# A change to a kernel

A Trainium2 kernel in Tile. Each change is traced through the code before it is run; then its result is given, and at the end why.

## The inputs

From the reference program:

~~~python
kernel_name = 'mk_seq_preln_d2_jaxref_r8_7569d6'
~~~

The reference program's inputs, by name, type and shape:

~~~text
L0_attn_x: float32 [4, 512, 256]
L0_attn_slope_rate: float32 [16, 1, 1]
L0_attn_W_qkvu: float32 [1024, 256]
L0_attn_W_out: float32 [256, 256]
L0_ffn_SU_ug: float32 [256]
L0_ffn_SU_dp: float32 [1024]
L0_ffn_Wscale_ug: float32 [2048]
L0_ffn_Wscale_dp: float32 [256]
L0_ffn_W_up: float32 [1024, 256]
L0_ffn_W_gate: float32 [1024, 256]
L0_ffn_W_down: float32 [256, 1024]
L1_attn_Wq: float32 [256, 256]
L1_attn_Wk: float32 [64, 256]
L1_attn_Wv: float32 [64, 256]
L1_attn_Wo: float32 [256, 256]
L1_ffn_ln_w: float32 [256]
L1_ffn_ff_ln_w: float32 [256]
L1_ffn_wq: float32 [256, 2048]
L1_ffn_wk: float32 [256, 512]
L1_ffn_wv: float32 [256, 512]
L1_ffn_wo: float32 [2048, 256]
L1_ffn_wg: float32 [256, 16]
L1_ffn_w1: float32 [16, 256, 256]
L1_ffn_w3: float32 [16, 256, 256]
L1_ffn_w2: float32 [16, 256, 256]
~~~

## The kernel

This version passes the check below. Parts that the changes do not touch are left out, as marked.

~~~python
from contextlib import ExitStack
import numpy as np
import concourse.bass as bass
import concourse.tile as tile
from concourse import mybir
from concourse._compat import with_exitstack
from concourse.masks import make_identity
F32 = mybir.dt.float32
I32 = mybir.dt.int32
AF = mybir.ActivationFunctionType
ALU = mybir.AluOpType
AX = mybir.AxisListType
P = 128
B = 4
S = 512
D = 256
NT = S // P
# ... lines 18 to 21 left out
TOP_K = 4
NEXP = 16
CAP = B * S
NSLOT = B * S * TOP_K // P + NEXP - 1
NFIRST = ((B - 1) * S * TOP_K - NEXP * (P - 1) + P - 1) // P
ROW = 288
# ... lines 28 to 94 left out
):
# ... lines 96 to 102 left out
    def open_psum(stack, name):
        pool_of["ps"] = stack.enter_context(
            tc.tile_pool(name=name, bufs=2, space=bass.MemoryType.PSUM)
# ... lines 106 to 144 left out
    def transposed_pair(dst, col, srcs, scale=None):
        pt = psum1("pt").rearrange("p (c n) -> p c n", c=KC)
        for i, src in enumerate(srcs):
            for c in range(KC):
                nc.tensor.transpose(
                    pt[:, c, i * P : (i + 1) * P], src[:, c * P : (c + 1) * P], ident
                )
        if scale is None:
# ... lines 153 to 178 left out
    def layernorm(b, pool, tag, bufs):
# ... lines 180 to 185 left out
        tiles = []
        for t in range(NT):
# ... lines 188 to 192 left out
            tiles.append(xn)
        return tiles
    def layernorm_T(b):
        tiles = layernorm(b, common, "xn", 6)
# ... lines 197 to 207 left out
    def project_tok(dst, srcT, tok, w, cols, chunks=None):
        chunks = list(range(w.shape[1])) if chunks is None else chunks
# ... lines 210 to 216 left out
    with ExitStack() as l0:
        wp = l0.enter_context(tc.tile_pool(name="w_l0", bufs=1))
        cst0 = wp.tile([P, C_L0], F32, tag="cst0", name="cst0")
        c_l0.append(cst0)
# ... lines 221 to 247 left out
        with ExitStack() as a0:
# ... lines 249 to 251 left out
            ps0 = a0.enter_context(
                tc.tile_pool(name="ps_a0", bufs=1, space=bass.MemoryType.PSUM)
# ... lines 254 to 266 left out
            xns, xnTs, kss, q2s, qds, vzs, uTs, ouTs, ssqs, invs, sms, pos, kds, sqs = (
                {} for _ in range(14)
# ... lines 269 to 285 left out
            def normal_T(b, half):
# ... lines 287 to 289 left out
                for i in range(2):
                    xn = xns.pop(b * NT + 2 * half + i)
# ... lines 292 to 329 left out
            def token_values(b, half):
# ... lines 331 to 335 left out
                for i in range(2):
# ... lines 337 to 339 left out
                    src = pv[:, i, :].rearrange("p (r e d) -> p r e d", e=2, d=16)
                    dst = vz.rearrange("p (r e) d -> p r e d", e=2)
                    for eo in range(2):
                        nc.scalar.copy(
                            dst[:, :, eo, 16 * eo : 16 * eo + 16], src[:, :, eo, :]
# ... lines 345 to 357 left out
            def scores(b, t):
# ... lines 359 to 361 left out
                for m in range(2):
                    for r in range(4):
                        rows = slice(32 * r, 32 * r + 32)
                        nc.tensor.matmul(
                            ss[r][:, m], lhsT=kss[b][rows, m, tok(t)],
                            rhs=q2s[b][rows, m, :, tok(t)], start=True, stop=True,
# ... lines 368 to 386 left out
            def next_state(b, t):
                pkv = bank("pkv")
                flat = vzs[b, t].rearrange("p h d -> p (h d)")
                for m in range(2):
                    vs = flat[:, m * 256 : (m + 1) * 256].rearrange(
                        "p (r x d) -> p r x d", x=4, d=16
                    )[:, :, 0:4:3, :]
                    nc.tensor.matmul(
# ... lines 395 to 397 left out
                        lhsT=kds[b, t][:, m * P : (m + 1) * P], rhs=vs,
# ... lines 399 to 412 left out
            def weigh0(b, t):
                po = ps0.tile([P, 512], F32, tag="po", name="po0")
                pos = po[:, :D].rearrange("p (m q) -> p m q", m=2)
                sm = sms.pop((b, t))
# ... lines 417 to 443 left out
            def square_sum(b, t):
                pq = bank("pssq")
                nc.tensor.matmul(
                    pq[:, 0:1], lhsT=sqs.pop((b, t)), rhs=ones0, start=True, stop=True
# ... lines 448 to 501 left out
            for n in range(B * NT):
# ... lines 503 to 507 left out
                elif b + 1 < B:
# ... lines 509 to 531 left out
        with ExitStack() as f0:
# ... lines 533 to 549 left out
            src, dst = wtmp, wdn
            for h in (1, 2, 4):
                sv, dv = (
                    w.rearrange("p (n two h) d -> p n two h d", two=2, h=h)
                    for w in (src, dst)
# ... lines 555 to 560 left out
                src, dst = dst, src
            wde = wp.tile([P, 8, D], F32, tag="wde", name="wde")
            for a in range(0, 8, 2):
                ph = psum1("phd").rearrange("p (i d) -> p i d", i=2)
                nc.tensor.matmul(
                    ph, lhsT=C("hpos"), rhs=src[:, a : a + 2, :], start=True, stop=True
# ... lines 567 to 604 left out
    wp4 = w4.enter_context(tc.tile_pool(name="w_a2", bufs=1))
# ... lines 606 to 618 left out
        wqs[i] = wp4.tile([P, KC, 2 * P], F32, tag="wq4", bufs=3, name="wq4")
# ... lines 620 to 624 left out
    dram = ctx.enter_context(
        tc.tile_pool(name="dram", bufs=1, space=bass.MemoryType.DRAM)
    )
    xs = dram.tile([NEXP * CAP, ROW], F32, tag="xs", name="xs")
    accs = [
        dram.tile([B * S + P, D], F32, tag=f"acc{i}", name=f"acc{i}") for i in range(2)
    ]
    lists = [dram.tile([P, 5], F32, tag=f"list{i}", name=f"list{i}") for i in range(2)]
# ... lines 633 to 637 left out
    zero = wp3.tile([P, ROW], F32, tag="zero", name="zero")
    nc.gpsimd.memset(zero, 0.0)
    def clear(rows):
        n, width = rows.shape
        nc.sync.dma_start(
            out=rows.rearrange("(n p) d -> p n d", p=P),
# ... lines 644 to 652 left out
    def rows(g):
        return slice(32 * g, 32 * g + 32)
    banks.close()
    with ExitStack() as a1:
# ... lines 657 to 660 left out
        psa = a1.enter_context(
            tc.tile_pool(name="ps_a1", bufs=7, space=bass.MemoryType.PSUM)
# ... lines 663 to 666 left out
        for i in range(2):
            v1 = ap1.tile([P, NT, 4, 32], F32, tag=f"v1_{i}", bufs=1, name=f"v1_{i}")
            nc.gpsimd.memset(v1, 1.0)
            v1s.append(v1)
        to_sums = [i + 16 if i < 16 else i for i in range(32)]
        xnTs, qp1, kr1, mT1, ao1, pv1 = ({} for _ in range(6))
        def rows_of(b):
            tiles = []
            for t in range(NT):
# ... lines 676 to 681 left out
                tiles.append(xn)
            xnTs[b] = ap1.tile([P, KC, S], F32, tag="xnT1", name="xnT1")
            return tiles
        def turn1(b, half, srcs):
            pt = unit1("pt1").rearrange("p (c n) -> p c n", c=KC)
            for i, src in enumerate(srcs):
                for c in range(KC):
                    nc.tensor.transpose(
                        pt[:, c, i * P : (i + 1) * P], src[:, c * P : (c + 1) * P], ident
# ... lines 691 to 699 left out
        def queries1(b, pair, i):
# ... lines 701 to 703 left out
            else:
                q = ap1.tile([P, S], F32, tag="qp", bufs=4, name="qp")
                nc.gpsimd.tensor_tensor(q, qparts.pop((b, pair)), part, ALU.add)
                qp1[b, pair] = q
        def keys1(b, i):
# ... lines 709 to 713 left out
            nc.gpsimd.tensor_tensor(kr1[b], kparts.pop(b), part, ALU.add)
# ... lines 715 to 740 left out
        def row_fill1(b, j, t):
            top = tops[NT * (b % 2) + t]
            for g in range(4):
                sc = unit1("sc")
                nc.tensor.matmul(
                    sc, lhsT=qp1[b, j // 2][rows(g), tok(t)],
                    rhs=kz1[b, j % 2][rows(g), :],
# ... lines 748 to 760 left out
        def col_fill1(b, j, c):
            us = [unit1("sT") for _ in range(4)]
            qr, km = qr1[b, j]
            for g in range(4):
                nc.tensor.matmul(
                    us[g], lhsT=km[rows(g), tok(c)], rhs=qr[rows(g), :],
# ... lines 767 to 772 left out
        def weigh1(b, j, c, pT):
            if c == 0:
                pv1[b, j] = psa.tile([P, 512], F32, tag="oT", bufs=1, name="oT")
            for g in range(4):
                nc.tensor.matmul(
                    pv1[b, j][rows(g), :], lhsT=v1s[b % 2][:, c, g, :],
                    rhs=pT[:, g, :], start=(c == 0), stop=(c == NT - 1),
                )
        def sums1(b, j):
# ... lines 782 to 784 left out
            nc.scalar.copy(raw, pv1.pop((b, j)))
# ... lines 786 to 815 left out
        def extra1():
            if fill1:
                fill1.pop(0)()
# ... lines 819 to 821 left out
        for k in range(-4 * NT, 4 * NT * B + 2):
# ... lines 823 to 826 left out
            if i == 3 and b + 1 < B:
                fill1.append(lambda b=b: values1(b + 1))
# ... lines 829 to 841 left out
            if held is not None:
# ... lines 843 to 848 left out
            if last is not None:
# ... lines 850 to 852 left out
            last = at + (pT,) if pT is not None else None
# ... lines 854 to 865 left out
    with ExitStack() as a2:
        a2.enter_context(tc.manual_schedule())
        rp = m1.enter_context(tc.tile_pool(name="route", bufs=1, side="right"))
        ap2 = a2.enter_context(tc.tile_pool(name="a2", bufs=2))
        units = []
        psu = a2.enter_context(
            tc.tile_pool(name="ps_a2", bufs=4, space=bass.MemoryType.PSUM)
        )
        units.append((psu, 4))
# ... lines 875 to 877 left out
        NU = 4 * B
        hTs, zs, krs, vsrs, qrs, lots, pend = ({} for _ in range(7))
        scores, probs, turned, heaps, wides, rsb, oTs, vds = ({} for _ in range(8))
        held = []
        putting_off = [False]
        def drain(fn):
            if putting_off[0]:
                held.append(fn)
            else:
                fn()
        def drain_one():
            if held:
                held.pop(0)()
        def norm_rows(b):
            hTs[b] = ap2.tile([P, KC, S], F32, tag="hT", bufs=2, name="hT")
            hn = []
            for t in range(NT):
                i = b * NT + t
                h = rp.tile([P, D], F32, tag="hn", bufs=4, name="hn")
# ... lines 897 to 900 left out
                hn.append(h)
            return hn
        def normed(b):
            zs[b] = rp.tile([P, NT, D], F32, tag="z", bufs=2, name="z")
# ... lines 905 to 910 left out
        def turn(dst, col, srcs, scale):
            pt = unit("pt").rearrange("p (c n) -> p c n", c=KC)
            for i, src in enumerate(srcs):
                for c in range(KC):
                    nc.tensor.transpose(
                        pt[:, c, i * P : (i + 1) * P], src[:, c * P : (c + 1) * P], ident
# ... lines 917 to 924 left out
        def rope_half(dst, half, w, at, hT, scale):
            pr = unit("pr")
            project(pr, w, slice(at, at + P), hT, slice(0, S))
            def leave():
                raw = ap2.tile([P, S], F32, tag="raw4", bufs=2, name="raw4")
# ... lines 930 to 936 left out
                ):
                    part = ap2.tile([P, S], F32, tag="part4", bufs=1, name="part4")
                    nc.gpsimd.tensor_tensor(part, raw, R(name), ALU.mult)
                    nc.gpsimd.tensor_tensor(dst[:, i, :], dst[:, i, :], part, op)
            drain(leave)
        def fetch_q(k):
            if k < 2 * NU:
                wqs[k] = wp4.tile([P, KC, 2 * P], F32, tag="wq4", bufs=3, name="wq4")
                nc.sync.dma_start(out=wqs[k], in_=w_q4[k % 8])
        def q_lo(k):
            if k >= 2 * NU:
                return
            qrs[k] = ap2.tile([P, 2, S], F32, tag="qr4", bufs=4, name="qr4")
            rope_half(qrs[k], 0, wqs[k], 0, hTs[k // 8], 1.0)
        def q_hi(k):
            if k >= 2 * NU:
                return
            rope_half(qrs[k], 1, wqs.pop(k), P, hTs[k // 8], 1.0)
            fetch_q(k + 3)
        def keys_lo(q):
            pend[q] = ap2.tile([P, 2, S], F32, tag="krq", bufs=1, name="krq")
            rope_half(pend[q], 0, wk4, 256 * (q % 2), hTs[q // 2], -0.125)
        def keys_hi(q):
            rope_half(pend[q], 1, wk4, 256 * (q % 2) + P, hTs[q // 2], -0.125)
        def twice(u):
            kr = ap2.tile([P, 2, S], F32, tag="kr4", bufs=2, name="kr4")
            part = slice(64 * (u % 2), 64 * (u % 2) + 64)
            for i in range(2):
                nc.sync.dma_start(
                    out=kr[64 * i : 64 * i + 64, :, :], in_=pend[u // 2][part, :, :]
                )
            krs[u] = kr
        def values(q, half):
            if half == 0:
                pend["v"] = ap2.tile([P, NT, 256], F32, tag="vs4", bufs=1, name="vs4")
            pv = unit("pv4").rearrange("p (t n) -> p t n", t=2)
            for i in range(2):
                project_tok(
                    pv[:, i, :], hTs[q // 2], tok(2 * half + i), wv4,
                    slice(256 * (q % 2), 256 * (q % 2) + 256),
                )
            vs = pend["v"]
# ... lines 979 to 998 stand in the diff
            ((0, 0, 0), (2, 0, P)),
            ((0, 1, 0), (2, 1, P)),
            ((1, 0, 0), (1, 1, 2 * P)),
        )
        PARTS = {"3": ((3, 0),), "02": ((0, 0), (2, P)), "1": ((1, 0),)}
        PHASE_OF = ("3", "3", "02", "02", "1")
        def fill(n):
            u, f = divmod(n, 5)
            if f == 0:
                for name in ("mx", "sm", "rs"):
                    lots[u, name] = ap2.tile([P, NT, 8], F32, tag=name, bufs=2, name=name)
            scs = [psu.tile([P, 512], F32, tag="sc", bufs=4, name="sc4") for _ in range(4)]
            for t, jj, at in FILLS[f]:
                w = (t + 1) * P
                for ab in range(2):
                    for s in range(4):
                        nc.tensor.matmul(
                            scs[s][:, at : at + w],
                            lhsT=qrs[2 * u + jj][rows(s), ab, tok(t)],
                            rhs=krs[u][rows(s), ab, :w],
                            start=(ab == 0), stop=(ab == 1),
                        )
            scores[n] = scs
        def least(n):
            u, f = divmod(n, 5)
            mx = lots[u, "mx"]
            probs[n] = []
            for s, sc in enumerate(scores.pop(n)):
                masked = ap2.tile([P, S], F32, tag=f"masked{s}", bufs=1, name="masked")
                for t, jj, at in FILLS[f]:
                    part = slice(at, at + (t + 1) * P)
                    i = 4 * jj + s
                    nc.vector.tensor_tensor_reduce(
                        masked[:, part], sc[:, part],
                        C("cmask")[:, S - (t + 1) * P :], 1.0, 3e38, ALU.add, ALU.min,
                        mx[:, t, i : i + 1],
                    )
                probs[n].append(masked)
        def exps(n, s):
# ... lines 1038 to 1045 left out
        def turn_blocks(n):
            u, f = divmod(n, 5)
            phase = PHASE_OF[f]
            if (u, phase) not in turned:
                turned[u, phase] = [
                    ap2.tile([P, 4, S], F32, tag=f"pT{g}", bufs=2, name="pT4")
                    for g in range(2)
                ]
            for s, p in enumerate(probs.pop(n)):
# ... lines 1055 to 1063 left out
        def weigh(u, phase, lo, hi):
            if lo == 0:
                heaps[u, phase] = [
                    unit("po4") for _ in range(4)
                ]
            for c in range(lo, hi):
                for a in range(4):
                    on = [
                        i for i, (t, _) in enumerate(PARTS[phase]) if 4 * t + a >= c
                    ]
                    if not on:
                        continue
                    first, last = on[0], on[-1] + 1
                    for g in range(2):
                        src = turned[u, phase][g][rows(a), :, :]
                        if len(on) == 2:
                            src = src.rearrange("p j (x n) -> p x j n", n=P)
                            src = src[:, 0:2, :, 32 * c : 32 * c + 32]
                        else:
                            at = PARTS[phase][first][1] + 32 * c
                            src = src[:, :, at : at + 32]
                        nc.tensor.matmul(
# ... lines 1086 to 1088 left out
                            lhsT=vsrs[u][rows(a), c, 64 * g : 64 * g + 64],
                            rhs=src, start=(c == 0), stop=(4 * PARTS[phase][first][0] + a == c),
                            skip_group_check=True,
                        )
        def invert(n):
            u, f = divmod(n, 5)
            if f in (1, 3, 4):
                for t, _ in PARTS[PHASE_OF[f]]:
                    nc.vector.reciprocal(lots[u, "rs"][:, t, :], lots[u, "sm"][:, t, :])
        def widen(u, t):
            wides[u, t] = ap2.tile([P, 8, 64], F32, tag="wide", bufs=2, name="wide")
# ... lines 1100 to 1102 left out
        def inverses(u, t):
            pq = unit("pq4")
            wide = wides.pop((u, t)).rearrange("p (j g) n -> p j (g n)", g=2)
            for j in range(4):
                nc.tensor.transpose(pq[:, tok(j)], wide[:, j, :], ident)
            rsb[u, t] = ap2.tile([P, S], F32, tag="rsb", bufs=2, name="rsb")
            to = rsb[u, t]
            drain(lambda: nc.scalar.copy(to, pq))
        def weighed(u, phase):
            heap = heaps.pop((u, phase))
            del turned[u, phase]
            for i, (t, _) in enumerate(PARTS[phase]):
                inv = rsb.pop((u, t)).rearrange("p (j n) -> p j n", j=4)
                oTs[u, t] = ap2.tile([P, 4, P], F32, tag="oT4", bufs=3, name="oT4")
                for a in range(4):
                    nc.vector.tensor_tensor(
                        oTs[u, t][:, :, 32 * a : 32 * a + 32],
                        heap[a][:, i * P : (i + 1) * P].rearrange("p (j n) -> p j n", j=4),
                        inv[:, :, 32 * a : 32 * a + 32], ALU.mult,
                    )
        def out_proj(u, t):
            py = unit("py4")
            oT = oTs.pop((u, t))
# ... lines 1126 to 1129 left out
                )
            z = zs[u // 4][:, t, :]
            def leave():
                y = ap2.tile([P, D], F32, tag="y4", bufs=2, name="y4")
                nc.scalar.copy(y, py[:, :D])
                nc.gpsimd.tensor_tensor(z, z, y, ALU.add)
            drain(leave)
        def route(b):
            z = zs[b]
            st = {}
            def squares():
                ssq = stat.tile([P, NT], F32, tag="ssq", name="ssq")
                for t in range(NT):
                    junk = rp.tile([P, D], F32, tag="hn", bufs=4, name="junk")
                    nc.scalar.activation(
                        junk, z[:, t, :], AF.Square, accum_out=ssq[:, t : t + 1]
                    )
                st["ssq"] = ssq
            def root():
                st["v"] = stat.tile([P, NT], F32, tag="rt_v", name="rt_v")
                nc.gpsimd.tensor_scalar(
                    st["v"], st["ssq"], 1.0 / D, EPS_RMS, ALU.mult, ALU.add
                )
                st["y"] = stat.tile([P, NT], F32, tag="rt_y", name="rt_y")
                nc.scalar.activation(st["y"], st["v"], AF.Ln)
                nc.scalar.activation(st["y"], st["y"], AF.Exp, scale=-0.5)
            def scale():
                y, r = st["y"], stat.tile([P, NT], F32, tag="rt_r", name="rt_r")
                nc.gpsimd.tensor_tensor(r, y, y, ALU.mult)
                nc.gpsimd.tensor_tensor(r, r, st["v"], ALU.mult)
                nc.gpsimd.tensor_scalar(r, r, -0.5, 1.5, ALU.mult, ALU.add)
                nc.gpsimd.tensor_tensor(r, r, y, ALU.mult)
                st["inv"] = r
                st["hn"] = []
                for t in range(NT):
                    h = rp.tile([P, D], F32, tag="hn", bufs=4, name="hn")
                    nc.gpsimd.tensor_scalar(
                        h, z[:, t, :], st["inv"][:, t : t + 1], None, ALU.mult
                    )
                    st["hn"].append(h)
# ... lines 1170 to 1176 stand in the diff
                    nc.gpsimd.memset(hx[:, D + NEXP :], 0.0)
                    i = b * NT + t
                    nc.gpsimd.tensor_copy(
                        hx[:, D + NEXP : D + NEXP + 1].bitcast(I32), idt[:, i : i + 1]
                    )
                    st["hx"].append(hx)
            def turn_half(half):
                if half == 0:
                    st["h2"] = rp.tile([P, KC, S], F32, tag="h2", bufs=1, name="h2")
                turn(
                    st["h2"], 2 * half * P, st["hn"][2 * half : 2 * half + 2],
                    SM("ff_ln_w"),
                )
            def logits():
                pl = unit("pl").rearrange("p (t n) -> p t n", t=NT)
                for t in range(NT):
                    project_tok(pl[:, t, :NEXP], st["h2"], tok(t), wg, slice(0, NEXP))
                st["lg"] = rp.tile([P, NT, NEXP], F32, tag="lg", bufs=1, name="lg")
                drain(lambda: nc.scalar.copy(st["lg"], pl[:, :, :NEXP]))
                st["rank"] = rp.tile([P, NT, NEXP], F32, tag="rank", bufs=1, name="rank")
            def residual():
                for t in range(NT):
                    xi = xt[b * NT + t]
                    nc.gpsimd.tensor_tensor(xi, xi, z[:, t, :], ALU.add)
            def ranks(half):
                ts = slice(2 * half, 2 * half + 2)
                shape = [P, 2, NEXP, NEXP]
                lg = st["lg"][:, ts, :]
                mine = lg.unsqueeze(3).to_broadcast(shape)
                other = lg.unsqueeze(2).to_broadcast(shape)
                both = rp.tile([P, 2, S], F32, tag="h2", bufs=1, name="both")
                above, same = (
                    both[:, i, :].rearrange("p (t e f) -> p t e f", e=NEXP, f=NEXP)
                    for i in range(2)
                )
                nc.vector.tensor_tensor(above, other, mine, ALU.is_gt)
                nc.vector.tensor_tensor(same, other, mine, ALU.is_equal)
                sv = same.rearrange("p t e f -> p t (e f)")
                nc.gpsimd.tensor_tensor(
# ... lines 1216 to 1223 left out
            def gates():
                lg = st["lg"]
                sel = rp.tile([P, NT, NEXP], F32, tag="selx", bufs=1, name="selx")
                nc.vector.tensor_scalar(sel, st["rank"], float(TOP_K), None, ALU.is_lt)
                mx = stat.tile([P, NT], F32, tag="mx", name="mx")
                nc.vector.tensor_reduce(mx, lg, AX.X, ALU.max)
                ex = rp.tile([P, NT, NEXP], F32, tag="ex", bufs=1, name="ex")
                nc.vector.tensor_tensor(
                    ex, lg, mx.unsqueeze(2).to_broadcast([P, NT, NEXP]), ALU.subtract
                )
                nc.scalar.activation(ex, ex, AF.Exp)
                st["ex"], st["sel"] = ex, sel
            def shares():
                ex, sel = st["ex"], st["sel"]
                nc.vector.tensor_tensor(ex, ex, sel, ALU.mult)
                den = stat.tile([P, NT], F32, tag="den", name="den")
                nc.vector.tensor_reduce(den, ex, AX.X, ALU.add)
                rden = stat.tile([P, NT], F32, tag="rden", name="rden")
                nc.vector.reciprocal(rden, den)
                for t in range(NT):
                    nc.gpsimd.tensor_scalar(
                        st["hx"][t][:, D : D + NEXP], ex[:, t, :], rden[:, t : t + 1],
                        None, ALU.mult,
                    )
            def places():
                sel = st["sel"]
                pc = unit("pc").rearrange("p (t n) -> p t n", n=NEXP)
                for t in range(NT):
                    for u in range(t + 1):
                        nc.tensor.matmul(
                            pc[:, t, :], lhsT=C("tri") if u == t else ones,
                            rhs=sel[:, u, :], start=(u == 0), stop=(u == t),
                        )
                for u in range(NT):
                    nc.tensor.matmul(
                        pc[:, NT, :], lhsT=ones, rhs=sel[:, u, :],
                        start=(u == 0), stop=(u == NT - 1),
                    )
                pos = rp.tile([P, NT, NEXP], F32, tag="pos", bufs=1, name="pos")
                nc.vector.tensor_tensor(
                    pos, pc[:, :NT, :], run.unsqueeze(1).to_broadcast([P, NT, NEXP]),
                    ALU.add,
                )
# ... lines 1267 to 1273 stand in the diff
                    )
                nc.vector.tensor_tensor(
                    eq, eq, st["pos"].unsqueeze(1).to_broadcast([P, TOP_K, NT, NEXP]),
                    ALU.mult,
                )
                at = rp.tile([P, TOP_K, NT], F32, tag="at", bufs=1, name="at")
                nc.vector.tensor_reduce(at, eq, AX.X, ALU.add)
                st["at"] = rp.tile([P, TOP_K, NT], I32, tag="ati", bufs=2, name="ati")
                nc.vector.tensor_copy(st["at"], at)
            def scatter(t, k):
                ins = nc.gpsimd.indirect_dma_start(
                    out=xs[:, :],
                    out_offset=bass.IndirectOffsetOnAxis(
                        ap=st["at"][:, k, t : t + 1], axis=0
                    ),
                    in_=st["hx"][t][:, :],
                    in_offset=None,
                )
                tc.declare_no_dep(ins.ins, group="scatter", reason="rows of their own")
                tc.declare_no_dep(ins.ins, group="last", reason="rows of their own")
                tc.declare_no_dep(ins.ins, group="reads", reason="rows of full tiles")
                tc.add_to_no_dep_group("last" if b == B - 1 else "scatter", ins.ins)
                scattered[b == B - 1].append(ins.ins.name)
                nc.gpsimd.memset(gap, 0.0)
            def turned_both():
                turn_half(1)
                routed.append(b)
            pause = (False, lambda: None)
            return [
                (False, squares), (False, root), (False, scale), (False, rows_out),
                (False, residual), (True, lambda: turn_half(0)), (True, turned_both),
                (True, logits), (False, lambda: ranks(0)), pause, (False, lambda: count(0)),
# ... lines 1306 to 1313 stand in the diff
        valid = wp1.tile([P, NSLOT], I32, tag="valid", name="valid")
        wats = wp1.tile([P, NSLOT], I32, tag="wats", name="wats")
        wrows = wp1.tile([P, NEXP], I32, tag="wrows", name="wrows")
        place = wp1.tile([P, NEXP], F32, tag="place", name="place")
        goes = wp1.tile([P, NSLOT], I32, tag="goes", name="goes")
        taken = wp1.tile([P, NEXP], F32, tag="taken", name="taken")
        nc.gpsimd.iota(goes, [[0, NSLOT]], base=B * S, channel_multiplier=1)
        nc.vector.memset(taken, 0.0)
        def plan_tiles(phase):
            lo, hi = PHASES[phase]
            pos = C("iota")
            def small(name, n=NEXP):
                return rp.tile([P, n], F32, tag=name, name=name)
            cnt, tiles, first = small("cnt"), small("tiles"), small("first")
            nc.vector.tensor_scalar(cnt, C("e16"), -float(CAP), 1.0, ALU.mult, ALU.add)
            nc.vector.tensor_tensor(cnt, cnt, run, ALU.add)
            cube = rp.tile([P, NEXP, NEXP], F32, tag="cube", name="cube")
            wide = [P, NEXP, NEXP]
            some = cnt
            if phase == 0:
                some = small("some")
                nc.vector.tensor_scalar(some, cnt, 0.5 - P, None, ALU.add)
            nc.vector.tensor_tensor(
                cube, some.unsqueeze(2).to_broadcast(wide),
                C("m128").unsqueeze(1).to_broadcast(wide), ALU.is_gt,
            )
            nc.vector.tensor_reduce(tiles, cube, AX.X, ALU.add)
            nc.vector.tensor_tensor(tiles, tiles, taken, ALU.subtract)
            nc.vector.tensor_tensor(
                cube, C("before").rearrange("p (e f) -> p e f", f=NEXP),
                tiles.unsqueeze(1).to_broadcast(wide), ALU.mult,
            )
            nc.vector.tensor_reduce(first, cube, AX.X, ALU.add)
            mine, past = small("mine"), small("past")
            nc.vector.tensor_scalar(mine, first, pos, None, ALU.is_le)
            nc.vector.tensor_tensor(past, first, tiles, ALU.add)
            nc.vector.tensor_scalar(past, past, pos, None, ALU.is_gt)
            nc.vector.tensor_tensor(mine, mine, past, ALU.mult)
            if phase == 0:
                nc.vector.tensor_scalar(
# ... lines 1354 to 1360 left out
                nc.vector.tensor_tensor(
                    cube, C("before").rearrange("p (e f) -> p e f", f=NEXP),
                    used.unsqueeze(1).to_broadcast(wide), ALU.mult,
                )
                nc.vector.tensor_reduce(ahead, cube, AX.X, ALU.add)
# ... lines 1366 to 1368 left out
                nc.vector.tensor_tensor(ahead, ahead, used, ALU.mult)
                nc.vector.tensor_tensor(place, place, ahead, ALU.add)
            info = rp.tile([P, 5, NEXP], F32, tag="info", name="info")
            off = small("off")
            if phase == 0:
                nc.vector.tensor_scalar(off, first, -1.0, None, ALU.mult)
            else:
                nc.vector.tensor_tensor(off, taken, first, ALU.subtract)
            nc.vector.tensor_scalar(off, off, float(P), None, ALU.mult)
            nc.vector.tensor_copy(info[:, 0, :], C("e16"))
            nc.vector.tensor_scalar(info[:, 1, :], C("e16"), float(CAP), None, ALU.mult)
            nc.vector.tensor_tensor(info[:, 1, :], info[:, 1, :], off, ALU.add)
            nc.vector.tensor_tensor(info[:, 2, :], cnt, off, ALU.subtract)
            nc.vector.tensor_scalar(info[:, 3, :], place, float(WIDE), None, ALU.mult)
            nc.vector.tensor_tensor(
                info[:, :4, :], info[:, :4, :],
                mine.unsqueeze(1).to_broadcast([P, 4, NEXP]), ALU.mult,
            )
            nc.vector.scalar_tensor_tensor(
                info[:, 4, :], place, pos, C("e16"), ALU.is_equal, ALU.mult
            )
            tab = small("tab", 5)
            nc.vector.memset(tab, 0.0)
            nc.vector.tensor_reduce(tab[:, :5], info, AX.X, ALU.add)
            at128 = small("at128", 1)
            nc.vector.tensor_scalar(at128, pos, float(P), None, ALU.mult)
            nc.vector.tensor_tensor(tab[:, 1:2], tab[:, 1:2], at128, ALU.add)
            nc.vector.tensor_tensor(tab[:, 2:3], tab[:, 2:3], at128, ALU.subtract)
            nc.sync.dma_start(out=lists[phase], in_=tab)
            nc.sync.dma_start(
                out=tall[:, lo:hi, :],
                in_=lists[phase][: hi - lo, :].unsqueeze(0).to_broadcast([P, hi - lo, 5]),
            )
            nc.vector.tensor_copy(starts[:, lo:hi], tall[:, lo:hi, 1])
            nc.vector.tensor_scalar(
                valid[:, lo:hi], tall[:, lo:hi, 2], C("iota"), None, ALU.is_gt
            )
            nc.vector.tensor_copy(wats[:, lo:hi], tall[:, lo:hi, 3])
            if phase == 0:
                nc.vector.tensor_scalar(
# ... lines 1409 to 1419 stand in the diff
                        piece()
                        break
                else:
                    return
        def fresh(b):
            hn = []
            return [
                (False, lambda: hn.extend(norm_rows(b))),
                (False, lambda: normed(b)),
                (True, lambda: turn(hTs[b], 0, hn[:2], SM("ln_w"))),
                (True, lambda: turn(hTs[b], 2 * P, hn[2:], SM("ln_w"))),
            ]
        start = fresh(0)
        for i in (0, 2, 3):
            start[i][1]()
        keys_lo(0)
        keys_hi(0)
        twice(0)
        q_lo(0)
        q_hi(0)
        twice(1)
        q_lo(1)
# ... lines 1442 to 1448 stand in the diff
            u, f = divmod(n, 5)
            v = u - 1
            on = u < NU
            q = u // 2 + 1
            putting_off[0] = on
            if made < B and u >= 4 * made - 2 and (made < 2 or made - 2 in routed):
                soon.extend(fresh(made))
                made += 1
            if u % 2 == 1 and q < 2 * B and f == 0:
                soon.append((True, lambda q=q: keys_lo(q)))
                soon.append((True, lambda q=q: keys_hi(q)))
                soon.append((False, lambda q=q: twice(2 * q)))
                soon.append((True, lambda q=q: values(q, 0)))
                soon.append((True, lambda q=q: values(q, 1)))
            if u % 4 == 0 and f == 4 and 0 < u < 4 * B:
                later.extend(route(u // 4 - 1))
                if u // 4 == B - 1:
# ... lines 1466 to 1474 stand in the diff
                widen(u, 3)
            if f == 0 and v >= 0:
                widen(v, 0)
                widen(v, 2)
            if f == 1 and v >= 0:
# ... lines 1480 to 1491 stand in the diff
                    inverses(v, 2)
                if f == 1:
                    out_proj(v, 3)
                    inverses(v, 1)
                if f == 2:
                    out_proj(v, 0)
                    out_proj(v, 2)
                if f == 3:
                    out_proj(v, 1)
            if on:
                if f == 1:
                    q_lo(2 * u + 2)
                if f == 2:
                    q_hi(2 * u + 2)
                if f == 3:
                    q_lo(2 * u + 3)
                    q_hi(2 * u + 3)
# ... lines 1509 to 1522 stand in the diff
                weigh(v, "1", 0, 8)
# ... lines 1524 to 1531 stand in the diff
        a2.close()
        w4.close()
        m1.enter_context(tc.manual_schedule())
        ep = m1.enter_context(tc.tile_pool(name="m1", bufs=2))
        pse = m1.enter_context(
            tc.tile_pool(name="ps_m1", bufs=1, space=bass.MemoryType.PSUM)
        )
        units.append((pse, 2))
        xin, hTs_, aTs, pas, gates_, w_at = ({} for _ in range(6))
        wp = w4.enter_context(tc.tile_pool(name="w_exp", bufs=1))
        wall = wp.tile([P, NEXP * WIDE], F32, tag="wall", name="wall")
        def fetch_weights(k):
            row = nc.values_load(
                wrows[0:1, k : k + 1], engines=[mybir.EngineType.SP],
                skip_runtime_bounds_check_because="an expert's number times 128",
            )
            ins = nc.sync.dma_start(
                out=wall[:, k * WIDE : (k + 1) * WIDE], in_=w_exp[bass.ds(row, P), :]
            )
            tc.declare_no_dep(ins.ins, group="uses", reason="of places read before")
        def matmul_expert(i, out, lhsT, at, n, **kw):
            ins = nc.tensor.matmul(
                out, lhsT=lhsT, rhs=wall[:, bass.ds(w_at[i] + at, n)], **kw
            )
            if i < NEXP:
                tc.add_to_no_dep_group("uses", ins.ins)
        def fetch_rows(i):
            x_at = nc.values_load(
                starts[0:1, i : i + 1], engines=[mybir.EngineType.SP],
                skip_runtime_bounds_check_because="a tile's start lies among the rows",
            )
            xin[i] = ep.tile([P, ROW], F32, tag="xin", bufs=4, name="xin")
            ins = nc.sync.dma_start(out=xin[i], in_=xs[bass.ds(x_at, P), :])
            if i < NFIRST:
                tc.declare_no_dep(ins.ins, group="last", reason="rows of full tiles")
                tc.add_to_no_dep_group("reads", ins.ins)
            for name in scattered[i >= NFIRST] if i in (0, NFIRST) else ():
                tc.add_manual_dep(
                    ins.ins, name,
                    mybir.DependencyInfo(
                        mybir.DependencyClass.Sync, mybir.DependencyReason.DATA
                    ),
                    reason="rows that the reads may take",
# ... lines 1575 to 1607 left out
            a = ep.tile([P, D], F32, tag="ax", name="ax")
            nc.vector.tensor_tensor(a, ph[:, D:], g, ALU.mult)
            pas[i] = a
        def turn_hidden(i):
            pt = pse.tile([P, 512], F32, tag="pa", name="pa")
            pt = pt[:, : 2 * P].rearrange("p (c n) -> p c n", c=2)
            for c in range(2):
                nc.tensor.transpose(pt[:, c, :], pas[i][:, c * P : (c + 1) * P], ident)
            aTs[i] = ep.tile([P, 2, P], F32, tag="aTx", name="aTx")
            nc.scalar.copy(aTs[i], pt)
        def give(i):
            py = pse.tile([P, 512], F32, tag="pyx", name="pyx")[:, :D]
            for c in range(2):
                matmul_expert(
                    i, py, aTs[i][:, c, :], (4 + c) * D, D,
                    start=(c == 0), stop=(c == 1),
                )
            y = ep.tile([P, D], F32, tag="yx", bufs=4, name="yx")
            nc.scalar.activation(y, py, AF.Copy, scale=gates_[i])
            nc.gpsimd.indirect_dma_start(
                out=accs[i % 2][:, :],
                out_offset=bass.IndirectOffsetOnAxis(ap=goes[:, i : i + 1], axis=0),
                in_=y[:, :],
                in_offset=None,
                compute_op=ALU.add,
            )
        fetch_weights(0)
        for i in range(3):
            fetch_rows(i)
        for n in range(-2, NSLOT + 1):
            if 0 <= n + 1 < NSLOT:
                hidden(n + 1)
                if n + 2 < NEXP:
                    fetch_weights(n + 2)
            if 0 <= n + 2 < NSLOT:
                address(n + 2)
                turn_in(n + 2)
            if 0 <= n < NSLOT:
                turn_hidden(n)
            if 0 <= n - 1 < NSLOT:
# ... lines 1648 to 1655 stand in the diff
        for b in range(B):
            for i, acc in enumerate(accs):
                sums[b, i] = sp.tile([P, NT, D], F32, tag=f"sum{b}{i}", name="sum")
                nc.sync.dma_start(
                    out=sums[b, i],
                    in_=acc[b * S : (b + 1) * S, :].rearrange("(t p) d -> p t d", p=P),
                )
        for b in range(B):
            nc.vector.tensor_tensor(sums[b, 0], sums[b, 0], sums[b, 1], ALU.add)
            for t in range(NT):
                nc.vector.tensor_tensor(
                    sums[b, 0][:, t, :], sums[b, 0][:, t, :], xt[b * NT + t], ALU.add
                )
            nc.sync.dma_start(
                out=out[b].rearrange("(t p) d -> p t d", p=P), in_=sums[b, 0]
            )
def _constants():
    f = np.float32
    p = np.arange(P)
    q = np.arange(P)[None, :]
    cst = np.zeros((P, C_N), f)
    cst[:, C_COLS["idx"]] = np.maximum(q - p[:, None], 0)
    cst[:, C_COLS["tri"]] = q >= p[:, None]
    cst[:, C_COLS["arr"]] = q + 1
    cst[:, C_COLS["bd"]] = (q // 16) == (p[:, None] // 16)
    cst[:, C_COLS["cmask"]][:, 384:] = np.where(q > p[:, None], f(1e30), f(0))
    cst[:, C_COLS["minus"]] = np.where(
        p[:, None] % 32 == [16, 1, 18, 3], f(-1), f(0)
    )
    cst[:, C_COLS["eo"]] = (p[:, None] // 16) % 2 == np.arange(2)[None, :]
    cst[:, C_COLS["karr"]] = P - (p[:, None] + 1)
    e = np.arange(NEXP)
    cst[:, C_COLS["iota"]] = p[:, None]
    cst[:, C_COLS["e16"]] = e
    cst[:, C_COLS["m128"]] = P * e
    cst[:, C_COLS["before"]] = (e[None, :] < e[:, None]).reshape(1, -1)
    had = np.ones((1, 1), f)
    while had.shape[0] < P:
        had = np.block([[had, had], [had, -had]])
    cst[:, C_COLS["hpos"]] = had
# ... lines 1696 to 1812 left out
def kernel(**inputs):
# ... lines 1814 to 1817 left out
    for name, a in _arrays(inputs).items():
        a = np.ascontiguousarray(a)
        arrays[f"in_{name}_dram"] = a
        args.append(
            nc.dram_tensor(
# ... lines 1823 to 1825 left out
    args.append(nc.dram_tensor("out_0_dram", (B, S, D), F32, kind="ExternalOutput").ap())
# ... lines 1827 to 1830 left out
~~~

## The check

Each version is built for the chip and then run in the instruction-level simulator with its race detector on. The run must end, and the outputs must be finite and agree with the reference within bounds. A version can fail by a data race, a semaphore race, a deadlock, NaN or inf, wrong values, a read of memory that it has not written, or a refusal by the build. The simulator fills memory that was never written with NaN and refuses most reads of bytes that still belong to an earlier tile. Tile gives a tile its slot at its first write; tiles of one tag take their slots in the order in which the code first writes them, while other ready work may be reordered; a deadlock over slots is found when the kernel is built.

## Change 1, to the kernel above

~~~diff
--- before.py
+++ after.py
@@ -979,20 +979,19 @@
             def leave():
                 nc.scalar.copy(vs[:, 2 * half : 2 * half + 2, :], pv)
                 if half == 1:
-                    vd = dram.tile([S, 256], F32, tag="vd", bufs=2, name="vd")
-                    nc.sync.dma_start(
-                        out=vd.rearrange("(t p) d -> p t d", p=P), in_=vs
-                    )
+                    vd = dram.tile([2, 32, 16, P], F32, tag="vd", bufs=2, name="vd")
+                    for p2 in range(2):
+                        for cc in range(4):
+                            nc.sync.dma_start(
+                                out=vd[p2, :, cc:16:4, :],
+                                in_=vs[rows(cc), :, P * p2 : P * p2 + P],
+                            )
                     vds[q] = vd
             drain(leave)
-        def spread(u):
-            vsr = ap2.tile([P, 16, P], F32, tag="vsr", bufs=2, name="vsr")
-            src = vds[u // 2][:, P * (u % 2) : P * (u % 2) + P]
-            for a in range(4):
-                nc.sync.dma_start(
-                    out=vsr[rows(a), :, :], in_=src.rearrange("(c i) d -> i c d", i=32)
-                )
-            vsrs[u] = vsr
+        def spread(u, a):
+            if a == 0:
+                vsrs[u] = ap2.tile([P, 16, P], F32, tag="vsr", bufs=2, name="vsr")
+            nc.sync.dma_start(out=vsrs[u][rows(a), :, :], in_=vds[u // 2][u % 2])
         FILLS = (
             ((3, 0, 0),),
             ((3, 1, 0),),
@@ -1170,7 +1169,7 @@
             def rows_out():
                 st["hx"] = []
                 for t in range(NT):
-                    hx = rp.tile([P, ROW], F32, tag="hx", bufs=4, name="hx")
+                    hx = rp.tile([P, ROW], F32, tag="hx", bufs=6, name="hx")
                     nc.gpsimd.tensor_tensor(
                         hx[:, :D], st["hn"][t], SM("ff_ln_row"), ALU.mult
                     )
@@ -1267,7 +1266,8 @@
                 nc.vector.tensor_tensor(run, pc[:, NT, :], run, ALU.add)
                 st["pos"] = pos
             def choose():
-                eq = rp.tile([P, TOP_K, NT, NEXP], F32, tag="eq", bufs=1, name="eq")
+                cube = rp.tile([P, NEXP, NEXP], F32, tag="cube", name="cube")
+                eq = cube.rearrange("p (k t) e -> p k t e", k=TOP_K)
                 for k in range(TOP_K):
                     nc.vector.tensor_scalar(
                         eq[:, k], st["rank"], float(k), None, ALU.is_equal
@@ -1306,8 +1306,7 @@
                 (False, lambda: ranks(1)), pause, (False, lambda: count(1)),
                 (False, gates), pause, (False, shares), (True, places), (False, choose),
             ] + [
-                (False, lambda t=t: [scatter(t, k) for k in range(TOP_K)])
-                for t in range(NT)
+                (None, lambda t=t, k=k: scatter(t, k)) for t in range(NT) for k in range(TOP_K)
             ]
         tall = wp1.tile([P, NSLOT, 5], F32, tag="tall", name="tall")
         starts = wp1.tile([P, NSLOT], I32, tag="starts", name="starts")
@@ -1409,11 +1408,13 @@
                     wrows, tall[:, :NEXP, 4], float(P), None, ALU.mult
                 )
         scattered = ([], [])
-        soon, later, routed = [], [], []
-        def extras(plain, banked):
-            left = {False: plain, True: banked}
+        soon, later, thin, routed = [], [], [], []
+        def extras(plain, banked, scatters=0):
+            left = {False: plain, True: banked, None: scatters}
+            while later and later[0][0] is None:
+                thin.append(later.pop(0))
             while True:
-                for queue in (soon, later):
+                for queue in (thin, soon, later):
                     if queue and left[queue[0][0]] > 0:
                         kind, piece = queue.pop(0)
                         left[kind] -= 1
@@ -1442,7 +1443,8 @@
         q_hi(1)
         values(0, 0)
         values(0, 1)
-        spread(0)
+        for a in range(4):
+            spread(0, a)
         normed(0)
         made = 1
         for n in range(5 * NU + 4):
@@ -1466,9 +1468,13 @@
                     later.append((False, lambda: plan_tiles(0)))
             if on and u % 2 == 0 and u > 0 and f == 0:
                 twice(u + 1)
-                spread(u)
-            if on and u % 2 == 0 and f == 2:
-                spread(u + 1)
+            if on and u % 2 == 0:
+                if u > 0 and f < 4:
+                    spread(u, f)
+                if f == 4:
+                    spread(u + 1, 0)
+            elif on and f < 3:
+                spread(u, f + 1)
             if 0 < n <= 5 * NU:
                 invert(n - 1)
             if f == 4 and on:
@@ -1480,12 +1486,10 @@
                 widen(v, 1)
             if on:
                 fill(n)
-            if f < 2 and v >= 0:
-                weighed(v, ("3", "02")[f])
+            if f < 3 and v >= 0:
+                weighed(v, ("3", "02", "1")[f])
             if 0 < n <= 5 * NU:
                 turn_blocks(n - 1)
-            if f == 2 and v >= 0:
-                weighed(v, "1")
             if v >= 0:
                 if f == 0:
                     inverses(v, 0)
@@ -1509,14 +1513,14 @@
                 if f == 4:
                     inverses(u, 3)
                 least(n)
-                if f == 4:
-                    extras(0, 2)
-                for i in ("..0123", "..0.123", ".0.12.3", "0.1.23", ".0.1.23")[f]:
+                if f in (0, 4):
+                    extras(0, 1 if f == 0 else 2)
+                for i in ("..0.123", "..0.123", ".0.123", "0.1.23", ".0.1.23")[f]:
                     drain_one() if i == "." else exps(n, int(i))
             while held:
                 drain_one()
             putting_off[0] = False
-            extras(2 if f in (2, 3) else 1, 2 if f in (2, 3) else 0)
+            extras(2 if f in (2, 3) or u > 12 else 1, 1 if f in (2, 3) else 0, 2)
             if f == 0 and v >= 0:
                 weigh(v, "02", 0, 12)
             if f == 1 and v >= 0:
@@ -1524,8 +1528,8 @@
                 del vsrs[v]
             if f == 4 and on:
                 weigh(u, "3", 0, 16)
-        while soon or later:
-            extras(9, 9)
+        while soon or later or thin:
+            extras(9, 9, 9)
         pieces = [piece for _, piece in route(B - 1)]
         pieces.pop(0)()
         pieces = pieces + [lambda: plan_tiles(1)]
@@ -1648,8 +1652,9 @@
                 give(n - 1)
             if 3 <= n + 3 < NSLOT:
                 fetch_rows(n + 3)
-            if pieces and n >= 0:
-                pieces.pop(0)()
+            for _ in range(2 if len(pieces) < 18 else 1):
+                if pieces and n >= 0:
+                    pieces.pop(0)()
         w4.close()
         sp = m1.enter_context(tc.tile_pool(name="sums", bufs=1))
         sums = {}
~~~

### Trace

1. Hunks in order.
- `values.leave`: `vd` becomes `[2, 32, 16, P]`, filled by eight DMAs from `vs`; `spread(u, a)` issues one DMA per call into `vsr` (2 slots).
- `rows_out`: tag `hx` goes from 4 to 6 slots.
- `choose`: `eq` is a view of a tile under tag `cube`, which `plan_tiles` also uses.
- `route`: 16 scatter pieces of kind `None`.
- `extras`: third queue `thin`, third budget.
- Main loop: `spread` calls moved; `weighed(v,"1")` goes before `turn_blocks`; a banked budget at f=0, smaller at f=2,3; new drain strings; final `while` includes `thin`.
- Last phase: two pieces per trip when fewer than 18 remain.

2. Is the new `vd` layout the old data? Old: `vsr[32a+i, c, d] = vd[32c+i, d]`, where row 128t+p came from `vs[p, t]`. So c=4t+cc and p=32cc+i. New: `vd[p2, :, cc:16:4, :]` from `vs[rows(cc), :, P*p2:...]` puts `vs[32cc+i, t]` at c=cc+4t. For cc=3 the slice gives 3, 7, 11, 15. Both sides are [32,4,128], and the eight writes cover every element once. The read `vds[u//2][u%2]` is [32,16,128], matching `vsr[rows(a), :, :]`. Same values; partitions are in dim 0, as the Trainium skill's SBUF page demands.

3. Is `vsrs[u]` complete before `weigh(u,"3",0,16)` at f=4? Even u>0: a=0..3 at f=0..3. Odd u: a=0 at the preceding f=4, a=1..3 at f=0..2. u=0 is filled before the loop; u=15 starts at u=14, f=4. All four quarters precede the read. Slots: u=2 starts at f=0 in the slot of tile 0, last read at u=1, f=1 (`del vsrs[v]`); tile 3 starts at u=2, f=4 in the slot of tile 1, last read at u=2, f=1. No later release is needed.

4. Does `vds[q]` exist before `spread(2q, 0)`? Trip u=1, with soon = keys_lo, keys_hi, twice, values 0, values 1. f=0 middle (0,1): keys_lo. f=0 and f=1 ends: head is banked, nothing. f=2 end (2,1): keys_hi, twice. f=3: values 0. f=4 middle (0,2): values 1, whose leave is drained in the same step. `spread(2,0)` comes at u=2, f=0, and `vds[1]` is set. `twice(2)` follows the keys_hi leave, which is immediate because `putting_off` is false there.

5. Does `fresh` crowd this? u=2: norm_rows f=0, normed f=1, turns at f=2 and f=3; `hTs[1]` precedes `q_lo(8)` at u=3, f=1. Route 0 enters at u=4, f=4 and runs squares. u=5: root, scale, rows_out (f=2), residual (f=3), values 1 and turn_half(0) in the f=4 middle. u=6: turned_both in the f=0 middle; fresh(2) is queued at f=1 and runs norm_rows; f=2 normed and a turn; f=3 the other turn; f=4 logits, ranks(0). `hTs[2]` is ready before u=7. u=10 repeats this for fresh(3).

6. Four `hn` slots: can `squares` or `scale` take one that a later turn must read? fresh(2) takes them after turned_both at u=6 and its turns end at f=3; route 1's squares come at u=8, f=4. No overlap. Can logits read `h2` while turned_both's leave is held? They land in different steps: u=6 f=0 against f=4; at u=14, f=0 against f=2. The drain between them closes it.

7. `hx`, the likeliest deadlock: rows_out of the next route needs the two spare slots plus those of tiles t=0,1, meaning eight scatters written before. Route 0: u=7 gives pause, count, ranks, pause, count, gates; u=8 gives pause, shares, then places, choose and 2 scatters at f=2. Totals: 4 at f=3, 6 at f=4, 8 and 10 at u=9 f=0,1, 12 at f=2. `for queue in (thin, soon, later)` puts these before rows_out at u=9, f=2. Twelve suffices.

8. The tighter case is u=13, where `u > 12` gives plain 2. Route 1 has 6 scatters by u=12, f=4; squares runs there. u=13, f=0: 8 scatters, then root and scale. f=1: 10 scatters, then rows_out and residual. Ten is at least eight, so tiles 0 and 1 are free to be released. Route 2 finishes all scatters in the final `while`; rows_out of route 3 comes later.

9. `plan_tiles(0)` sits behind the scatters in `later`, but once they move to `thin` it may run ahead. It reads `run`, `taken` and constants, never `xs`; the reading `fetch_rows` comes after the `while` empties `thin`, so `scattered[0]` is full. `cube` has 16·16 elements, as `eq` had 4·4·16, and `eq`'s last read is in `choose`, before any `plan_tiles` tile. No crossing.

10. PSUM units. The helper `unit` is left out; `units.append((psu, 4))` suggests four. The f=0 step: inverses(v,0), inverses(v,2), plus one new banked piece: three held, and "..0.123" has three drains. f=1 has three, f=2 three, f=3 three, f=4 three (one inverse, two banked). A heap of four is allocated at step end after the `while held`, and the next step calls `weighed` before any unit user. Each drain string still holds 0 to 3 once.

11. `weighed(v,"1")` earlier: it needs the heap from f=1, and `rsb[v,1]` from `inverses(v,1)`, drained at f=1. The oT4 slot comes from `out_proj(v,3)` at f=1. `turn_blocks` at f=2 serves phase "3" of u, a different key.

12. Last phase: 19+16=35 pieces, minus squares, plus plan_tiles(1) is 35. n=0..17 take one each, leaving 17 = 16 scatters and the plan; n=18..25 take two, n=26 the plan. NFIRST=4239//128=33, so `fetch_rows(33)` falls at n=30. `starts[33]` and `scattered[1]` exist by then.

13. Space: `hx` grows by 2304 bytes and `eq` gives back 1024, so 1280 net per partition in `rp`; the total cannot be formed from the printed lines.

14. No fault found. The riskiest access is `hx` reuse at u=13, closed by the order of queues in `extras` with ten scatters written. What remains is the unseen space and the unit helper. The forecast is a pass.

Verdict before the run: it passes the check (chance of passing: 88 in 100).

### Result

The version passed the check. It also gave the right result on a Trainium2 chip.

## Why change 1 passed

A near version deadlocked:

~~~text
DeadlockException: Deadlock detected!
Tile hx_11089 (needed by I-11090, InstTensorTensor from kernel.py::1173) is waiting for a slot of tag 'hx' (without tag= or offset=, a tile's tag is its name) of pool 'route' (bufs=6); all of that tag's slots are held by hx_11077, hx_11081, hx_11085, hx_8389, hx_8393, hx_8397.
Tile wq4_11729 (needed by I-11730, InstDMACopy from kernel.py::945) is waiting for a slot of tag 'wq4' (without tag= or offset=, a tile's tag is its name) of pool 'w_a2' (bufs=3); all of that tag's slots are held by wq4_10442, wq4_11023, wq4_11131.
If the tiles on a line above must be live at the same time, raise bufs= for their tag or give some of them another tag.
[cut]
~~~

From that version to this one:

~~~diff
--- before.py
+++ after.py
@@ -1521,5 +1521,5 @@
                 drain_one()
             putting_off[0] = False
-            extras(2 if f in (2, 3) or u > 12 else 1, 1 if f in (2, 3) else 0, 2 if u > 13 else 1)
+            extras(2 if f in (2, 3) or u > 12 else 1, 1 if f in (2, 3) else 0, 2)
             if f == 0 and v >= 0:
                 weigh(v, "02", 0, 12)
~~~

The tightest place is tag `hx`. `rows_out` writes four tiles per block, six slots exist, and an old tile is released only after its four scatters. Two new tiles use the spare slots, so eight old scatters must be written before `rows_out`, or the scatters needed stand behind it in the code. This is slot accounting in the code, and the message shows it.

The line that keeps it right is `extras(2 if f in (2, 3) or u > 12 else 1, 1 if f in (2, 3) else 0, 2)`, with `thin` first in `for queue in (thin, soon, later)`. Recounted: route 0's scatters start at u=8, f=2, two per step, so 12 are written by `rows_out` at u=9, f=2. Route 1's give 10 by u=13, f=1, where `u > 12` speeds the plain pieces.

The near version had `2 if u > 13 else 1`, so one scatter per step in both places: 6 and 5. Either finishes old tile 0 but not tile 1. The message fits: three old `hx` tiles (likely t=1 to 3) and three new ones hold the six slots, and the fourth new tile waits. Which block is meant is not named; u=9 comes first in written order. The `wq4` line is likely a consequence.

The trace in hindsight. One clause of step 9 is false: the last block's `choose` runs in the final loop, after `plan_tiles(0)`, so not every `eq` is read before any `plan_tiles` tile. Its conclusion stands, because each `cube` tile is used only within its own call. Step 7 decided it: eight scatters are needed before `rows_out`, and 12 are written. Step 8 rightly called u=13 tighter, and the recount gives its 10. The near message confirms the mechanism: with one scatter per step those counts become 6 and 5, both under eight.

Step 10 leaned on the left-out `unit`, and step 13 could not total the space; the pass settles that the build found room and no slot cycle.

To carry over. When release work is moved into a queue with a per-step budget, count, at each later allocation of that tag, how many releasing instructions are already written; redo the count where another budget speeds up the allocating pieces.
